# A change to a kernel

A Trainium2 kernel in raw Bass. Each change is traced through the code before it is run; then its result is given, and at the end why.

## The inputs

From the reference program:

~~~python
kernel_name = 'mk_conv_seq_d4_conv_nchw1024_r4_b827c9'
~~~

The reference program's inputs, by name, type and shape:

~~~text
x: float32 [1, 256, 32, 32]
L0_conv_mask: float32 [1, 4, 8, 8]
L0_conv_w1: float32 [64, 64, 1, 1]
L0_conv_w2: float32 [64, 16, 3, 3]
L0_conv_w3: float32 [256, 16, 1, 1]
L1_conv_w1: float32 [64, 256, 1, 1]
L1_conv_gn1_scale: float32 [64]
L1_conv_gn1_bias: float32 [64]
L1_conv_w_off: float32 [27, 64, 3, 3]
L1_conv_b_off: float32 [27]
L1_conv_w2: float32 [64, 64, 3, 3]
L1_conv_gn2_scale: float32 [64]
L1_conv_gn2_bias: float32 [64]
L1_conv_w3: float32 [256, 64, 1, 1]
L1_conv_gn3_scale: float32 [256]
L1_conv_gn3_bias: float32 [256]
L2_conv_w1: float32 [64, 256, 1, 1]
L2_conv_b1: float32 [64]
L2_conv_w_off: float32 [18, 64, 3, 3]
L2_conv_b_off: float32 [18]
L2_conv_w2: float32 [64, 64, 3, 3]
L2_conv_b2: float32 [64]
L2_conv_w3: float32 [256, 64, 1, 1]
L2_conv_b3: float32 [256]
L3_conv_theta_w: float32 [16, 256]
L3_conv_theta_b: float32 [16]
L3_conv_phi_w: float32 [16, 256]
L3_conv_phi_b: float32 [16]
L3_conv_g_w: float32 [16, 256]
L3_conv_g_b: float32 [16]
L3_conv_w_w: float32 [256, 16]
L3_conv_w_b: float32 [256]
L3_conv_bn_gamma: float32 [256]
L3_conv_bn_beta: float32 [256]
~~~

## The kernel

This version passes the check below. Parts that the changes do not touch are left out, as marked.

~~~python
from contextlib import ExitStack
import concourse.bass as bass
from concourse import mybir
F32 = mybir.dt.float32
F32R = mybir.dt.float32r
I32 = mybir.dt.int32
ALU = mybir.AluOpType
ACT = mybir.ActivationFunctionType
P = 128
C = 256
CT = C // P
H = W = 32
N = H * W
HALF = N // 2
TILES = N // P
ROWS = P // W
HID = 64
TAPS = 9
DENSE = 3
# ... lines 20 to 22 left out
PARTS = [(0, 4), (4, GTAPS)]
PART_PAIRS = [range(0, 2), range(2, PAIRS)]
UNITS = len(PARTS) * TILES
# ... lines 26 to 37 left out
GROUPS0 = 4
G0 = HID // GROUPS0
D = 16
# ... lines 41 to 44 left out
FIRST = [("w1c", CT * G0), ("w1m", CT * GROUPS0), ("mask", 64), ("w2c", TAPS * G0),
         ("w2m", GROUPS0), ("w3c", HID), ("w3m", GROUPS0), ("ident", P)]
SECOND = [("g2", P), ("g8", P), ("base", 3 * TILES * TAPS), ("dbase", 3 * CHUNKS), ("sel", 3 * DENSE), ("ramp", W + P),
          ("b1w1", CT * HID), ("b1off", TAPS * 27), ("b1boff", 27), ("b1w2", PAIRS * HID), ("b1wd", DENSE * HID), ("b1w3", C),
          ("gn1s", 1), ("gn1b", 1), ("gn2s", 1), ("gn2b", 1), ("gn3s", CT), ("gn3b", CT),
          ("b2w1", CT * HID), ("b2off", TAPS * 18), ("b2boff", 18), ("b2w2", PAIRS * HID), ("b2wd", DENSE * HID), ("b2w3", C),
          ("b2b1", 1), ("b2b2", 1), ("b2b3", CT),
# ... lines 52 to 57 stand in the diff
B_OFF = 4
B_V = 0
B_V2 = 7
B_D = [4, 5]
B_Y = 6
# ... lines 63 to 65 left out
def conv_chain(nc, x_in, first_in, second_in, wb_in, out):
    with ExitStack() as ctx:
        def sb(name, shape, dt=F32):
            return ctx.enter_context(nc.sbuf_tensor(name, shape, dt))
        def sem(name):
            return ctx.enter_context(nc.semaphore(name))
        x0 = sb("x0", [P, CT, N])
        x1 = sb("x1", [P, CT, N])
        x2 = sb("x2", [P, CT, N])
        x3 = x1
# ... lines 76 to 78 left out
        fld = {}
        for tile, fields in ((first, FIRST), (second, SECOND)):
            at = 0
            for name, n in fields:
                fld[name] = tile[:, at:at + n]
                at += n
        ident = fld["ident"]
        mask_x = sb("mask_x", [HID, 8, W])
# ... lines 87 to 100 stand in the diff
        low = sb("low", [P, 2, TILES * TAPS])
        row_y = sb("row_y", [P, TILES * TAPS])
        dist = sb("dist", [P, 2, TILES * TAPS])
# ... lines 104 to 116 left out
        V = sb("V", [P, TILES, 2, HID])
        V2 = sb("V2", [P, TILES, HID])
        VS = sb("VS", [P, DENSE, HID])
# ... lines 120 to 122 left out
        hat_x = sb("hat_x", [P, DENSE, N])
# ... lines 124 to 128 left out
        st = sb("st", [P, CT, 2, 6])
        mv = sb("mv", [P, CT, 2])
        gm = sb("gm", [P, CT, 2])
        var = sb("var", [P, CT])
        rstd = sb("rstd", [P, CT])
        sc = sb("sc", [P, CT])
        nb = sb("nb", [P, CT])
# ... lines 136 to 138 left out
        pgT = feat[0:2 * D]
        pg = sb("pg", [P, TILES, 2 * D])
        th = sb("th", [2 * D, N])
        mt = sb("mt", [D, D])
        at_w = sb("at_w", [D + 1, C])
        ps = ctx.enter_context(nc.psum_tensor("ps", [P, 8, 512], F32))
# ... lines 145 to 154 left out
        s_c1 = [sem(f"s_c1_{b}") for b in range(3)]
        s_pad = [sem(f"s_pad{b}") for b in range(3)]
# ... lines 157 to 162 left out
        s_c2 = [sem(f"s_c2_{b}") for b in range(3)]
        s_hid = [sem(f"s_hid{b}") for b in range(3)]
        s_c3 = [sem(f"s_c3_{b}") for b in range(3)]
        s_t = [sem(f"s_t{b}") for b in range(3)]
        s_xa = [sem(f"s_xa{b}") for b in range(3)]
        s_xd = [sem(f"s_xd{b}") for b in range(3)]
# ... lines 169 to 175 left out
        s_ftA, s_ftD = sem("s_ftA"), sem("s_ftD")
# ... lines 177 to 202 left out
        s_th, s_pgT = sem("s_th"), sem("s_pgT")
        s_mtm, s_mt, s_atm, s_at = sem("s_mtm"), sem("s_mt"), sem("s_atm"), sem("s_at")
        s_wy, s_out = sem("s_wy"), sem("s_out")
        s_finA, s_finD = sem("s_finA"), sem("s_finD")
        s_yo = [sem(f"s_yo{m}") for m in range(CT)]
# ... lines 208 to 213 stand in the diff
            return ap.rearrange("p (y x) -> p y x", x=W)
        def quarter(m, h):
            return ps[:, B_C3 + 2 * m + h, :]
        def chunks_at(u):
            return range(sum(BESIDE[:u]), sum(BESIDE[:u + 1]))
# ... lines 219 to 225 stand in the diff
        def turn(*which):
            return order.index(which) % len(B_D), order.index(which) // len(B_D)
# ... lines 228 to 230 left out
        def table_source(part):
            return (feat_t[:, part * TILES // 2:(part + 1) * TILES // 2]
                    .rearrange("p t s e -> p t (s e)"))
        @block.sync
        def _(sp):
# ... lines 236 to 238 left out
            sp.dma_start(at_w[D:D + 1, :], wb_in).then_inc(s_wb, 16)
            for b in range(2):
                sp.wait_ge(s_ftA, b + 1)
# ... lines 242 to 248 stand in the diff
        @block.gpsimd
        def _(pool):
# ... lines 251 to 254 left out
            pool.memset(feat[:, N:], 0.0).then_inc(s_const, 1)
            pool.memset(half_neg[:], -0.5).then_inc(s_const, 1)
            pool.memset(th[:], 1.0).then_inc(s_const, 1)
            def power(norm, p, m):
                pool.wait_ge(s_var, norm)
                pool.tensor_tensor(rstd[0:p, 0:m], var[0:p, 0:m], half_neg[0:p, 0:m],
                                   ALU.pow).then_inc(s_pow, 1)
            def gathers(b):
                pool.wait_ge(s_tab[b], 32)
                for t in range(TILES):
# ... lines 265 to 269 left out
                    for k in range(GTAPS):
                        n = t * TAPS + k
                        pool.indirect_dma_start(
# ... lines 273 to 281 stand in the diff
        @block.vector
        def _(dve):
            steps = [0]
            bias_steps = [0]
            def then(ins):
# ... lines 287 to 295 stand in the diff
                                                   op0=ALU.mult, op1=ALU.add)
                    ins.then_inc(s_mv, 1) if i == m - 1 else then(ins)
            def scale_bias(norm, p, m, mean, gamma, beta):
                then(dve.tensor_scalar(nb[0:p, 0:m], mean, -1.0, None, ALU.mult))
                dve.wait_ge(s_pow, norm)
                then(dve.tensor_tensor(sc[0:p, 0:m], rstd[0:p, 0:m], gamma, ALU.mult))
                for i in range(m):
                    dve.scalar_tensor_tensor(out=nb[0:p, i:i + 1], in0=nb[0:p, i:i + 1],
                                             scalar=sc[0:p, i:i + 1], in1=beta[:, i:i + 1],
# ... lines 305 to 307 left out
            def group_norm(norm, p, m, gamma, beta):
                dve.wait_ge(s_gm, norm)
                then(dve.tensor_copy(gm[0:p, 0:m, :],
                                     ps[0:p, B_OM, 0:2 * m].rearrange("p (m s) -> p m s", s=2)))
                for i in range(m):
                    then(dve.scalar_tensor_tensor(out=var[0:p, i:i + 1], in0=gm[0:p, i, 0:1],
                                                  scalar=gm[0:p, i, 0:1], in1=gm[0:p, i, 1:2],
                                                  op0=ALU.mult, op1=ALU.subtract))
                dve.tensor_scalar(var[0:p, 0:m], var[0:p, 0:m], -1.0, EPS, ALU.mult,
                                  ALU.add).then_inc(s_var, 1)
                scale_bias(norm, p, m, gm[0:p, 0:m, 0], gamma, beta)
            dve.wait_ge(s_first, 16)
            w1c = fld["w1c"].rearrange("p (t o) -> p t o", t=CT)
            w1m = fld["w1m"].rearrange("p (t g) -> p t g", t=CT)
            dve.tensor_tensor(w1bd[:], w1c[:, :, None, :].to_broadcast([P, CT, GROUPS0, G0]),
                              w1m[:, :, :, None].to_broadcast([P, CT, GROUPS0, G0]),
                              ALU.mult).then_inc(s_wbd, 1)
            then(dve.tensor_copy(mask_x[:].rearrange("p y (x r) -> p (y x) r", r=4),
                                 fld["mask"][0:HID, :, None].to_broadcast([HID, 64, 4])))
            then(dve.tensor_copy(mask[0:HID].rearrange("p (y r x) -> p y r x", r=4, x=W),
                                 mask_x[:, :, None, :].to_broadcast([HID, 8, 4, W])))
            w2c = fld["w2c"].rearrange("p (t o) -> p t o", t=TAPS)
            then(dve.tensor_tensor(w2bd, w2c[:, :, None, :].to_broadcast([P, TAPS, GROUPS0, G0]),
                                   fld["w2m"][:, None, :, None].to_broadcast([P, TAPS, GROUPS0, G0]),
                                   ALU.mult))
            w2 = w2bd.rearrange("p t g o -> p t (g o)")
# ... lines 334 to 341 stand in the diff
                dve.wait_ge(s_c1[0], h + 1)
                then(dve.tensor_tensor(half(m0[0:HID], h), ps[0:HID, B_C1 + h, :],
                                       half(mask[0:HID], h), ALU.mult))
                dve.scalar_tensor_tensor(out=half(m0[0:HID], h), in0=half(m0[0:HID], h), scalar=0.0,
                                         in1=half(mask[0:HID], h), op0=ALU.max,
                                         op1=ALU.mult).then_inc(s_masked, 1)
            dve.wait_ge(s_masked, 2)
            for h in range(2):
                dve.wait_ge(s_hi[0], h + 1)
                dve.tensor_tensor(split[HID:P, half_rows(h), 1:1 + W], as_rows(half(m0[0:HID], h)),
# ... lines 352 to 354 left out
            base = fld["base"].rearrange("p (a t k) -> p a t k", a=3, k=TAPS)
            dve.tensor_copy(sel[:].rearrange("p d a q -> p (d a) q"),
                            fld["sel"][:, :, None].to_broadcast([P, 3 * DENSE, P])).then_inc(s_sel, 1)
            dve.tensor_copy(ramp[:], fld["ramp"][0:1, :]).then_inc(s_sel, 1)
            dbase = fld["dbase"].rearrange("p (a d t) -> p a d t", a=3, d=DENSE)
            def offset_operands(b):
                bo = fld[f"b{b + 1}boff"].rearrange("p (a k) -> p a k", k=TAPS)
                dve.tensor_tensor(dbias[b][:, 0:3 - b], dbase[:, 0:3 - b],
                                  bo[:, 0:3 - b, GTAPS:, None].to_broadcast([P, 3 - b, DENSE, TILES]),
                                  ALU.add).then_inc(s_dbias, 1)
                n = (3 - b) * TAPS
                for a in range(3 - b):
                    dve.tensor_tensor(bias_pos[b][:, a], base[:, a],
                                      bo[:, a, None, :].to_broadcast([P, TILES, TAPS]),
                                      ALU.add).then_inc(s_bpos, 1)
                w = fld[f"b{b + 1}off"].rearrange("p (t o) -> p t o", o=n)
                then(dve.tensor_copy(offw[b][:, :, 0, 0:n], w))
                dve.tensor_tensor(offw[b][:, :, 1, 0:n], w, offw[b][:, :, 0, 0:n].bitcast(F32),
                                  ALU.subtract).then_inc(s_offw, 1)
            offset_operands(0)
            for h in range(2):
# ... lines 376 to 386 stand in the diff
            offset_operands(1)
            def split_image(b):
                for h in range(2):
                    rows = slice(1 + h * H // 2, 1 + (h + 1) * H // 2)
                    src = as_rows(half(feat, h))
                    dve.wait_ge(s_pad[b], h + 1)
                    hi = split[0:HID, rows, 1:1 + W]
                    dve.tensor_copy(hi, src).then_inc(s_hi[b], 1)
                    dve.wait_ge(s_hi[b], h + 1)
                    dve.tensor_tensor(split[HID:P, rows, 1:1 + W], src, hi.bitcast(F32),
                                      ALU.subtract).then_inc(s_lo[b], 1)
            def weigh(b):
                dve.wait_ge(s_V, 3 * b + 3)
                dve.tensor_scalar(V2[:].rearrange("p t e -> p (t e)"), ps[:, B_V2, :], -1.0, None,
                                  ALU.mult).then_inc(s_weigh, 1)
                dve.tensor_reduce(VS[:, 2], ps[:, B_V2, :].rearrange("p (t e) -> p e t", e=HID),
                                  mybir.AxisListType.X, ALU.add).then_inc(s_weigh, 1)
                dve.tensor_scalar(V[:].rearrange("p t d e -> p (t d e)"),
                                  ps[:, B_V:B_V + 2, :].rearrange("p h n -> p (h n)"), -1.0, None,
                                  ALU.mult).then_inc(s_weigh, 1)
                dve.tensor_reduce(VS[:, 0:2].rearrange("p d e -> p (d e)"),
                                  ps[:, B_V:B_V + 2, :].rearrange("p h (t e) -> p e (h t)", e=2 * HID),
                                  mybir.AxisListType.X, ALU.add).then_inc(s_weigh, 1)
            def sampling(b):
# ... lines 411 to 417 stand in the diff
                    dve.wait_ge(s_bpos, 5)
                for h in range(2):
                    om = (ps[:, B_OM + h, 0:TILES * SLOT]
                          .rearrange("p (t s o) -> p t s o", s=2, o=SLOT))
                    tiles = slice(h * TILES // 2, (h + 1) * TILES // 2)
                    n = slice(h * TILES // 2 * TAPS, (h + 1) * TILES // 2 * TAPS)
# ... lines 424 to 432 left out
                    then(dve.tensor_scalar(low[:, :, n], pos[:, 0:2, n], -0.5, 0.0, ALU.add, ALU.max))
# ... lines 434 to 450 left out
                if b == 0:
                    dve.wait_ge(s_sig, 1)
                    then(dve.tensor_tensor(hat_m[:], hat[:, :, 1, :],
                                           sig[:, None, :].to_broadcast([P, 2, TILES * TAPS]), ALU.mult))
# ... lines 455 to 457 left out
                dve.tensor_tensor(
                    w4, hx.rearrange("p r n -> p n r")[:, :, :, None].to_broadcast([P, TILES * TAPS, 2, 2]),
                    hy.rearrange("p r n -> p n r")[:, :, None, :].to_broadcast([P, TILES * TAPS, 2, 2]),
                    ALU.mult).then_inc(s_w4, 1)
                dve.wait_ge(s_w4, b + 1)
            def modulate(i):
                dve.wait_ge(s_hx, i + 1)
                for h in range(2):
                    n, count = turn(0, i, 2, h)
# ... lines 467 to 475 stand in the diff
                    if c % TILES == 0:
                        if b == 0:
# ... lines 478 to 482 left out
                        dve.wait_ge(s_dense, cd - SRING + 1)
                    dve.scalar_tensor_tensor(out=S[cd % SRING], in0=near_y[:, cd % HRING], scalar=1.0,
# ... lines 485 to 492 stand in the diff
                    done = b * UNITS + u
                    w = corner_w[:, (t * TAPS + k0) * CORNERS:(t * TAPS + k1) * CORNERS]
# ... lines 495 to 497 left out
                    dve.tensor_tensor(
# ... lines 499 to 501 left out
                        .to_broadcast([P, k1 - k0, CORNERS, HID]), ALU.mult).then_inc(s_gw, 1)
# ... lines 503 to 509 left out
                    dve.wait_ge(s_ga, done + 1)
                    if done >= 4:
# ... lines 512 to 532 stand in the diff
                                         scalar=sc[:, m:m + 1], in1=half(x1[:, m, :], h),
                                         op0=ALU.mult, op1=ALU.add).then_inc(s_t[1], 1)
            split_image(2)
            sampling(1)
            taps_and_corners(1)
            for q, (h, m) in enumerate(LAST_QUARTERS):
                if m:
                    dve.wait_ge(s_c3[2], q + 1)
                    dve.tensor_scalar(half(x3[:, m, :], h), quarter(m, h), fld["b2b3"][:, m:m + 1], 0.0,
                                      ALU.add, ALU.max).then_inc(s_xd[2], 1)
            for h in range(2):
                dve.wait_ge(s_pgm, h + 1)
                tiles = slice(h * TILES // 2, (h + 1) * TILES // 2)
                dve.tensor_tensor(pg[:, tiles], ps[:, B_OM + h, 0:TILES * D]
                                  .rearrange("p (t e) -> p t e", e=2 * D),
                                  fld["pgb"][:, None, :].to_broadcast([P, TILES // 2, 2 * D]),
                                  ALU.add).then_inc(s_pg, 1)
            dve.wait_ge(s_mtm, 1)
            dve.tensor_scalar(mt[:], ps[0:D, B_SMALL, 0:D], 1.0 / N, None, ALU.mult).then_inc(s_mt, 1)
            dve.wait_ge(s_atm, 1)
            dve.tensor_copy(at_w[0:D, :], ps[0:D, B_SMALL, 0:C]).then_inc(s_at, 1)
# ... lines 554 to 558 left out
            dve.tensor_scalar(var[:], mv[:, :, 1], EPS, None, ALU.add).then_inc(s_var, 1)
            scale_bias(4, P, CT, mv[:, :, 0], fld["bns"], fld["bnb"])
            for h in range(2):
# ... lines 562 to 565 left out
                dve.tensor_tensor(half(yo[:, 0, :], h), half(yo[:, 0, :], h), half(x3[:, 0, :], h),
                                  ALU.add).then_inc(s_yo[0], 1)
        @block.scalar
        def _(act):
# ... lines 570 to 573 left out
            for h in range(2):
                act.wait_ge(s_masked, h + 1)
                act.activation(split[0:HID, half_rows(h), 1:1 + W], as_rows(half(m0[0:HID], h)),
                               ACT.Copy).then_inc(s_hi[0], 1)
            for h in range(2):
# ... lines 579 to 595 stand in the diff
                    act.activation(half(om_sb, h), ps[0:2 * SLOT, B_OFF + h, :],
                                   ACT.Copy).then_inc(s_omA, 1)
                for h in range(2):
                    act.wait_ge(s_omA, 2 * b + h + 1)
                    act.activation(half(om_split[0:2 * SLOT], h), half(om_sb, h),
                                   ACT.Copy).then_inc(s_omhi, 1)
# ... lines 602 to 605 left out
                for r in range(2):
                    act.activation(absd[:, r], dist[:], ACT.Abs, bias=float(r)).then_inc(s_abs, 1)
                act.wait_ge(s_abs, 2 * b + 2)
                act.activation(hat[:], absd[:], ACT.Relu, scale=-1.0, bias=1.0).then_inc(s_hat, 1)
            def prepare_x(b, i):
# ... lines 611 to 615 left out
                for h in range(2):
                    n, count = turn(b, i, 0, h)
                    act.wait_ge(s_full[n], count + 1)
                    act.activation(half(near_x, h), ps[:, B_D[n], :], ACT.Abs,
                                   bias=dbias[b][:, 0, i, 0:1]).then_inc(s_free[n], 1)
# ... lines 621 to 623 left out
                act.activation(hat_x[:, i], near_x[:], ACT.Relu, scale=-1.0, bias=1.0).then_inc(s_hx, 1)
            def prepare_modulation(b, i):
                if i:
                    act.wait_ge(s_hxm, i)
                for h in range(2):
                    n, count = turn(b, i, 2, h)
                    act.wait_ge(s_full[n], count + 1)
                    act.activation(half(mod_x, h), ps[:, B_D[n], :], ACT.Sigmoid,
                                   bias=dbias[b][:, 2, i, 0:1]).then_inc(s_free[n], 1)
# ... lines 633 to 638 left out
            def chunk(b, c):
# ... lines 640 to 642 left out
                if cd >= HRING:
                    act.wait_ge(s_S, cd - HRING + 1)
                act.activation(near_y[:, cd % HRING], ps[:, B_Y:B_Y + 2, :].rearrange("p h n -> p (h n)"), ACT.Abs,
# ... lines 646 to 660 stand in the diff
                for u in range(UNITS):
                    for c in chunks_at(u + AHEAD):
                        chunk(b, c)
                    if u == UNITS - 1 and b:
                        hidden(0)
                    t, part = divmod(u, len(PARTS))
                    act.wait_ge(s_st, b * UNITS + u + 1)
                    q = PART_PAIRS[part]
                    act.activation(sT[:, t % 2, q.start:q.stop], ps[:, B_ST[part], 0:len(q) * P]
# ... lines 670 to 687 stand in the diff
            hidden(1)
            phi_g(0)
# ... lines 690 to 696 stand in the diff
                act.activation(half(yo[:, 0, :], h), quarter(0, h), ACT.Identity,
                               scale=sc[:, 0:1], bias=nb[:, 0:1]).then_inc(s_finA, 1)
                act.wait_ge(s_finD, h + 1)
                act.activation(half(yo[:, 1, :], h), half(yo[:, 1, :], h), ACT.Identity,
                               bias=nb[:, 1:2]).then_inc(s_yo[1], 1)
        @block.tensor
        def _(pe):
            def keep_clock(bank, n, operand=ident):
# ... lines 705 to 725 stand in the diff
                pe.matmul(ps[0:p, B_OM, 0:2 * m], matrix[0:p, 0:p],
                          mv[0:p, 0:m, :].rearrange("p m s -> p (m s)"),
                          start=True, stop=True).then_inc(s_gm, 1)
            def features(b):
                for t in range(TILES):
                    for side in range(2):
                        if t == 0 and side == 0:
                            pe.wait_ge(s_pad[b + 1], 1)
                        if t == TILES // 2 - 1 and side == 1:
# ... lines 735 to 741 stand in the diff
                keep_clock(7, IDLE[10 + b])
                pe.wait_ge(s_offw, b + 1)
                def to_pixels(h):
                    pe.wait_ge(s_omA, 2 * b + h + 1)
                    for t in range(TILES // 2):
                        om = pe.transpose(ps[:, B_OM + h, t * 2 * SLOT:(t + 1) * 2 * SLOT],
                                          half(om_sb, h)[:, t * P:(t + 1) * P],
                                          ident[0:2 * SLOT, 0:2 * SLOT])
                    om.then_inc(s_om, 1)
                for h in range(2):
                    for k in range(TAPS):
                        if h == 0 and k % 6 == 0:
                            pe.wait_ge(s_lo[b + 1], k // 6 + 1)
                        r = h * H // 2 + k // 3
                        om = pe.matmul(ps[:, B_OFF + h, :],
                                       offw[b][:, k].rearrange("p s o -> p (s o)"),
                                       split[:, r:r + H // 2, k % 3:k % 3 + W],
                                       start=(k == 0), stop=(k == TAPS - 1))
                        if h and k == 3:
                            to_pixels(0)
                    om.then_inc(s_omc, 1)
# ... lines 763 to 774 stand in the diff
                                       dense_weights[0:HID, 0:2 * HID], start=True, stop=True)
                    mm.then_inc(s_V, 1)
                if b:
                    pe.wait_ge(s_ny, CHUNKS)
                for t in range(TILES):
                    mm = pe.matmul(ps[:, B_V2, t * HID:(t + 1) * HID], feat[:, t * P:(t + 1) * P],
                                   dense_weights[0:HID, 2 * HID:], start=True, stop=True)
                mm.then_inc(s_V, 1)
                def positions(u):
                    for i, axis in prepared_at(u, b):
                        for h in range(2):
                            if axis == 1:
                                dst, full = ps[:, B_Y + h, :], s_y
# ... lines 788 to 791 left out
                            else:
                                n, count = turn(b, i, axis, h)
                                dst, full = ps[:, B_D[n], :], s_full[n]
                                if count:
                                    pe.wait_ge(s_free[n], count)
                            mm = pe.matmul(dst, sel[:, i, axis, :], half(om_split, h),
                                           start=True, stop=(axis == 2))
                            if axis < 2:
                                own = (ramp[:, None, 0:W] if axis == 0
                                       else ramp[:, h * H // 2:(h + 1) * H // 2, None])
                                mm = pe.matmul(dst, ramp[:, W:],
                                               own.to_broadcast([1, H // 2, W]),
                                               start=False, stop=True)
                            mm.then_inc(full, 1)
                def dense(c):
                    pe.wait_ge(s_S, b * CHUNKS + c + 1)
                    i, t = divmod(c, TILES)
                    if t == 0:
# ... lines 810 to 819 stand in the diff
                            mm.then_inc(s_c2[b + 1], 1)
                    mm.then_inc(s_dense, 1)
                def pairs(u):
                    return PART_PAIRS[u % 2]
                def contract(u):
# ... lines 825 to 831 stand in the diff
                if b == 0:
                    pe.wait_ge(s_sel, 2)
                pe.wait_ge(s_omlo, 2 * b + 2)
                positions(-1)
                def residual_at(u):
                    i = u - (UNITS - len(RESIDUAL))
                    return QUARTERS[sum(RESIDUAL[:i]):sum(RESIDUAL[:i + 1])] if i >= 0 else []
                for u in range(UNITS):
# ... lines 840 to 844 left out
                    done = b * UNITS + u
# ... lines 846 to 853 left out
                    for q in pairs(u):
                        mm = pe.transpose(ps[:, B_ST[part], q % 2 * P:(q % 2 + 1) * P],
                                          GS[:, t % 2, 2 * q:2 * q + 2, :].rearrange("p k e -> p (k e)"), ident)
                    mm.then_inc(s_st, 1)
# ... lines 858 to 863 left out
                contract(UNITS - 1)
            tpgw = fld["tpgw"].rearrange("p (t e) -> p t e", e=4 * D)
            def theta_phi_g(h):
# ... lines 867 to 873 stand in the diff
                pe.wait_ge(s_pgT, h + 1)
                for t in range(TILES // 2):
                    tr = pe.transpose(ps[:, B_OM + h, t * 2 * D:(t + 1) * 2 * D],
                                      half(pgT, h)[:, t * P:(t + 1) * P], ident[0:2 * D, 0:2 * D])
                tr.then_inc(s_pgm, 1)
# ... lines 879 to 882 left out
            for t in range(CT):
                pe.wait_ge(s_x[t], 16)
                for h in range(2):
                    mm = pe.matmul(ps[0:HID, B_C1 + h, :], w1bd[:, t].rearrange("p g o -> p (g o)"),
                                   half(x0[:, t, :], h), start=(t == 0), stop=(t == CT - 1))
                    if t == CT - 1:
                        mm.then_inc(s_c1[0], 1)
            residual(x0, QUARTERS[:3])
            pe.wait_ge(s_wbd, 2)
            for h in range(2):
                for k in range(TAPS):
# ... lines 894 to 896 left out
                    mm = pe.matmul(ps[:, B_OM + h, :], w2s[:, k].rearrange("p s o -> p (s o)"),
                                   split[:, r0:r0 + H // 2, k % 3:k % 3 + W],
                                   start=(k == 0), stop=(k == TAPS - 1))
                mm.then_inc(s_c2[0], 1)
            residual(x0, QUARTERS[3:])
            pe.wait_ge(s_wbd, 3)
            conv3(0, w3bd[:].rearrange("p g o -> p (g o)"), False)
# ... lines 904 to 917 stand in the diff
            conv1(2, fld["b2w1"].rearrange("p (t o) -> p t o", o=HID), x2, (s_xa[1], s_xd[1]))
            keep_clock(7, IDLE[7])
            features(1)
            deform(1, fld["b2w2"], fld["b2wd"])
# ... lines 922 to 930 left out
            for t in range(TILES):
                mm = pe.matmul(ps[0:D, B_SMALL, 0:D], pg[:, t, D:2 * D], pg[:, t, 0:D],
                               start=(t == 0), stop=(t == TILES - 1))
            mm.then_inc(s_mtm, 1)
            keep_clock(7, IDLE[15])
            pe.wait_ge(s_mt, 1)
            pe.matmul(ps[0:D, B_SMALL, 0:C], mt[:], fld["www"][0:D], start=True, stop=True).then_inc(s_atm, 1)
# ... lines 938 to 944 left out
def constants():
# ... lines 946 to 950 left out
    wm = np.zeros((P, GROUPS0), np.float32)
    wm[p, p % HID // G0] = 1
    k = np.arange(TAPS)
    base = np.zeros((P, 3, TILES, TAPS), np.float32)
    t = np.arange(TILES)[None, :, None]
    base[:, 0] = (p % W)[:, None, None] + k % 3 - 1 + 0 * t
    base[:, 1] = (p // W)[:, None, None] + ROWS * t + k // 3 - 1
    dbase = np.zeros((P, 3, DENSE, TILES), np.float32)
    dbase[:, 0] = (GTAPS + np.arange(DENSE))[None, :, None] % 3 - 1 - (p % W)[:, None, None]
    dbase[:, 1] = ((GTAPS + np.arange(DENSE))[None, :, None] // 3 - 1 - (p // W)[:, None, None]
                   - ROWS * np.arange(TILES)[None, None, :])
    sel = np.zeros((P, DENSE, 3), np.float32)
    for i in range(DENSE):
        for axis in range(3):
# ... lines 965 to 971 stand in the diff
    import numpy as np
    packed = np.zeros((P, width(fields)), np.float32)
    at = 0
    for name, n in fields:
        a = parts[name]
        a = a.reshape(a.shape[0], -1)
        packed[:a.shape[0], at:at + a.shape[1]] = a
        at += n
    return packed
def lay_out(i):
    import numpy as np
    def col(v):
        return v.reshape(-1, P).T
    def twice(v):
        return np.concatenate([v, v]).reshape(P, 1)
    def taps(w):
        return np.tile(w.reshape(w.shape[0], HID, TAPS).transpose(1, 2, 0), (2, 1, 1))
    def channels(w):
        return w.reshape(w.shape[0], CT, P).transpose(2, 1, 0)
    def dense(w):
        return w.reshape(HID, HID, TAPS)[:, :, GTAPS:].transpose(1, 2, 0)
# ... lines 993 to 998 stand in the diff
    w1 = i["L0_conv_w1"].reshape(CT, 2, G0, HID).transpose(1, 3, 0, 2).reshape(P, CT * G0)
    m = i["L0_conv_mask"].reshape(GROUPS0, 64)
    w3 = i["L0_conv_w3"].reshape(GROUPS0, HID, G0).transpose(0, 2, 1).reshape(HID, HID)
    w2 = taps(i["L0_conv_w2"].reshape(GROUPS0, G0, G0, 3, 3).transpose(1, 0, 2, 3, 4)
# ... lines 1003 to 1019 stand in the diff
        "pgb": rows(np.concatenate([i["L3_conv_phi_b"], i["L3_conv_g_b"]])),
        "thb": i["L3_conv_theta_b"].reshape(D, 1),
        "www": i["L3_conv_w_w"].T, "bns": col(i["L3_conv_bn_gamma"]), "bnb": col(i["L3_conv_bn_beta"]),
    })
    return {"x": i["x"].reshape(CT, P, N), "first": pack(FIRST, parts), "second": pack(SECOND, parts),
            "w_b": i["L3_conv_w_b"].reshape(1, C)}
def kernel(**inputs):
    import numpy as np
    import concourse.bacc as bacc
    from concourse.bass_utils import run_bass_kernel_spmd as run
    arrays = {f"in_{k}": np.ascontiguousarray(v)
              for k, v in lay_out({k: np.asarray(v) for k, v in inputs.items()}).items()}
    nc = bacc.Bacc("TRN2", target_bir_lowering=False, num_devices=1)
    args = [nc.dram_tensor(k, a.shape, mybir.dt.from_np(a.dtype), kind="ExternalInput").ap()
# ... lines 1034 to 1038 left out
~~~

## The check

Each version is built for the chip and then run in the instruction-level simulator with its race detector on. The run must end, and the outputs must be finite and agree with the reference within bounds. A version can fail by a data race, a semaphore race, a deadlock, NaN or inf, wrong values, a read of memory that it has not written, or a refusal by the build. The simulator fills memory that was never written with NaN and refuses most reads of bytes that still belong to an earlier tile.

## Change 1, to the kernel above

~~~diff
--- before.py
+++ after.py
@@ -52,6 +52,8 @@
           ("tpgw", CT * 4 * D), ("pgb", 2 * D), ("thb", 1), ("www", C),
           ("bns", CT), ("bnb", CT)]
 B_C1 = 0
+B_FT = [1, 0]
+B_TPG = [1, 0]
 B_OM = 2
 B_ST = [2, 3]
 B_SMALL = 3
@@ -87,14 +89,14 @@
         mask = sb("mask", [P, N])
         w1bd = sb("w1bd", [P, CT, GROUPS0, G0])
         w2s = sb("w2s", [P, TAPS, 2, HID], F32R)
-        w3bd = sb("w3bd", [HID, GROUPS0, HID])
+        w3bd = sb("w3bd", [P, GROUPS0, HID])
         feat = sb("feat", [HID, N + W])
         split = sb("split", [P, PW, PW], F32R)
         offw = [sb(f"offw{b}", [P, TAPS, 4, SLOT], F32R) for b in range(2)]
         om_sb = sb("om_sb", [2 * SLOT, N])
         om_split = sb("om_split", [P, N], F32R)
         m0 = sb("m0", [P, N])
-        hid = 3 * [sb("hid", [HID, N])]
+        hid = 3 * [sb("hid", [P, HALF])]
         feat_t = sb("feat_t", [P, TILES, 2, HID])
         bias_pos = [sb(f"bias_pos{b}", [P, 3, TILES, TAPS]) for b in range(2)]
         pos = sb("pos", [P, 3, TILES * TAPS])
@@ -208,6 +210,8 @@
         block = ctx.enter_context(nc.Block())
         def half(ap, h):
             return ap[:, h * HALF:(h + 1) * HALF]
+        def side(h):
+            return slice(h * HID, (h + 1) * HID)
         def half_rows(h):
             return slice(1 + h * H // 2, 1 + (h + 1) * H // 2)
         def as_rows(ap):
@@ -219,7 +223,8 @@
         def prepared_at(u, b):
             return [(i, axis) for i in range(DENSE) for axis in range(3 - b)
                     if PREPARE[i][axis] == u]
-        QUARTERS = [(h, m) for h in range(2) for m in range(CT)]
+        QUARTERS = [(h, m) for m in range(CT) for h in range(2)]
+        OUT_QUARTERS = [(h, m) for h in range(2) for m in range(CT)]
         LAST_QUARTERS = [(0, 1), (0, 0), (1, 0), (1, 1)]
         order = [(b, i, axis, h) for b in range(2) for i in range(DENSE)
                  for axis in range(0, 3 - b, 2) for h in range(2)]
@@ -242,7 +247,7 @@
                 sp.dma_start(table_rows(table[b], 0), table_source(0)).then_inc(s_tab[b], 16)
                 sp.wait_ge(s_ftD, b + 1)
                 sp.dma_start(table_rows(table[b], 1), table_source(1)).then_inc(s_tab[b], 16)
-            for h, m in QUARTERS:
+            for h, m in OUT_QUARTERS:
                 sp.wait_ge(s_yo[m], h + 1)
                 sp.dma_start(half(out[m], h), half(yo[:, m, :], h)).then_inc(s_out, 16)
             sp.wait_ge(s_out, 16 * len(QUARTERS))
@@ -273,9 +278,9 @@
                             out=G[:, done % RING, k, :], out_offset=None, in_=table[b],
                             in_offset=bass.IndirectOffsetOnAxis(ap=idx[b][:, n:n + 1], axis=1),
                         ).then_inc(s_gather[b][t][int(k >= PARTS[1][0])], 16)
-            power(1, HID, 1)
+            power(1, P, 1)
             gathers(0)
-            power(2, HID, 1)
+            power(2, P, 1)
             power(3, P, CT)
             gathers(1)
             power(4, P, CT)
@@ -287,9 +292,9 @@
                 steps[0] += 1
                 ins.then_inc(s_d, 1)
                 dve.wait_ge(s_d, steps[0])
-            def channel_stats(norm, p, m):
+            def channel_stats(p, m, parts):
                 for i in range(m):
-                    then(dve.bn_aggr(mv[0:p, i, :], st[0:p, i, :, :].rearrange("p a b -> p (a b)")))
+                    then(dve.bn_aggr(mv[0:p, i, :], st[0:p, i, 0:parts, :].rearrange("p a b -> p (a b)")))
                 for i in range(m):
                     ins = dve.scalar_tensor_tensor(out=mv[0:p, i, 1:2], in0=mv[0:p, i, 0:1],
                                                    scalar=mv[0:p, i, 0:1], in1=mv[0:p, i, 1:2],
@@ -334,8 +339,8 @@
             then(dve.tensor_copy(w2s[:, :, 0], w2))
             dve.tensor_tensor(w2s[:, :, 1], w2, w2s[:, :, 0].bitcast(F32),
                               ALU.subtract).then_inc(s_wbd, 1)
-            dve.tensor_tensor(w3bd[:], fld["w3c"][0:HID, None, :].to_broadcast([HID, GROUPS0, HID]),
-                              fld["w3m"][0:HID, :, None].to_broadcast([HID, GROUPS0, HID]),
+            dve.tensor_tensor(w3bd[:], fld["w3c"][:, None, :].to_broadcast([P, GROUPS0, HID]),
+                              fld["w3m"][:, :, None].to_broadcast([P, GROUPS0, HID]),
                               ALU.mult).then_inc(s_wbd, 1)
             dve.wait_ge(s_const, 6)
             for h in range(2):
@@ -376,11 +381,11 @@
                 dve.wait_ge(s_low, h + 1)
                 then(dve.tensor_tensor(half(m0[0:HID], h), ps[0:HID, B_OM + h, :],
                                        half(m0[0:HID], h), ALU.add))
-                dve.scalar_tensor_tensor(out=half(hid[0], h), in0=half(m0[0:HID], h), scalar=0.0,
+                dve.scalar_tensor_tensor(out=hid[0][side(h)], in0=half(m0[0:HID], h), scalar=0.0,
                                          in1=half(mask[0:HID], h), op0=ALU.max,
                                          op1=ALU.mult).then_inc(s_hid[0], 1)
             for q, (h, m) in enumerate(QUARTERS):
-                if m:
+                if h:
                     dve.wait_ge(s_c3[0], q + 1)
                     dve.tensor_scalar(half(x1[:, m, :], h), quarter(m, h), 0.0, None,
                                       ALU.max).then_inc(s_xd[0], 1)
@@ -411,7 +416,7 @@
                 axes = 3 - b
                 dve.wait_ge(s_tr, 2 * b + 2)
                 dve.tensor_copy(feat_t[:, TILES // 2:].rearrange("p j s e -> p (j s e)"),
-                                ps[:, B_C1 + 1, :]).then_inc(s_ftD, 1)
+                                ps[:, B_FT[1], :]).then_inc(s_ftD, 1)
                 if b:
                     dve.wait_ge(s_w4, 1)
                 if not b:
@@ -467,9 +472,6 @@
                     dve.wait_ge(s_free[n], count + 1)
                 dve.tensor_tensor(hat_x[:, i], hat_x[:, i], mod_x[:], ALU.mult).then_inc(s_hxm, 1)
                 dve.wait_ge(s_hxm, i + 1)
-            def hidden_stats(h):
-                dve.wait_ge(s_c2[1], h + 1)
-                then(dve.bn_stats(st[0:HID, 0, h, :], ps[0:HID, B_C1 + h, :]))
             def taps_and_corners(b):
                 def product(c):
                     cd = b * CHUNKS + c
@@ -485,8 +487,6 @@
                                              in1=hat_x[:, c // TILES], op0=ALU.min,
                                              op1=ALU.mult).then_inc(s_S, 1)
                 for u in range(UNITS):
-                    if u == UNITS - 1 and not b:
-                        hidden_stats(0)
                     chunks = list(chunks_at(u + 1))
                     t, part = divmod(u, len(PARTS))
                     k0, k1 = PARTS[part]
@@ -512,21 +512,21 @@
                         dve.wait_ge(s_st, done - 3)
                     dve.tensor_tensor(GS[:, t % 2, k0:k1], GA[:, 0, k0:k1], GA[:, 1, k0:k1],
                                       ALU.add).then_inc(s_gs, 1)
-            for h in range(2):
-                dve.wait_ge(s_c1[1], h + 1)
-                then(dve.bn_stats(st[0:HID, 0, h, :], ps[0:HID, B_C1 + h, :]))
-            channel_stats(1, HID, 1)
-            group_norm(1, HID, 1, fld["gn1s"][0:HID], fld["gn1b"][0:HID])
+            dve.wait_ge(s_c1[1], 1)
+            then(dve.bn_stats(st[:, 0, 0, :], ps[:, B_C1, :]))
+            channel_stats(P, 1, 1)
+            group_norm(1, P, 1, fld["gn1s"], fld["gn1b"])
             split_image(1)
             sampling(0)
             taps_and_corners(0)
-            hidden_stats(1)
-            channel_stats(2, HID, 1)
-            group_norm(2, HID, 1, fld["gn2s"][0:HID], fld["gn2b"][0:HID])
+            dve.wait_ge(s_c2[1], 2)
+            then(dve.bn_stats(st[:, 0, 0, :], ps[:, B_C1, :]))
+            channel_stats(P, 1, 1)
+            group_norm(2, P, 1, fld["gn2s"], fld["gn2b"])
             for q, (h, m) in enumerate(QUARTERS):
                 dve.wait_ge(s_c3[1], q + 1)
                 then(dve.bn_stats(st[:, m, h, :], quarter(m, h)))
-            channel_stats(3, P, CT)
+            channel_stats(P, CT, 2)
             group_norm(3, P, CT, fld["gn3s"], fld["gn3b"])
             for h, m in QUARTERS:
                 dve.scalar_tensor_tensor(out=half(x2[:, m, :], h), in0=quarter(m, h),
@@ -579,17 +579,18 @@
                 act.wait_ge(s_c2[0], h + 1)
                 act.activation(half(m0[0:HID], h), ps[HID:P, B_OM + h, :], ACT.Copy).then_inc(s_low, 1)
             for q, (h, m) in enumerate(QUARTERS):
-                if not m:
+                if not h:
                     act.wait_ge(s_c3[0], q + 1)
                     act.activation(half(x1[:, m, :], h), quarter(m, h), ACT.Relu).then_inc(s_xa[0], 1)
             def features(b, scale, bias):
-                for h in range(2):
-                    act.wait_ge(s_c1[b], h + 1)
-                    act.activation(half(feat, h), ps[0:HID, B_C1 + h, :], ACT.Relu,
-                                   scale=scale, bias=bias).then_inc(s_pad[b], 1)
+                act.wait_ge(s_c1[b], 1)
+                for h in range(2):
+                    act.activation(half(feat, h), ps[side(h), B_C1, :], ACT.Relu,
+                                   scale=1.0 if scale is None else scale[side(h), 0:1],
+                                   bias=bias[side(h), 0:1]).then_inc(s_pad[b], 1)
             def sampling(b):
                 act.wait_ge(s_tr, 2 * b + 1)
-                act.activation(feat_t[:, 0:TILES // 2].rearrange("p j s e -> p (j s e)"), ps[:, B_C1, :],
+                act.activation(feat_t[:, 0:TILES // 2].rearrange("p j s e -> p (j s e)"), ps[:, B_FT[0], :],
                                ACT.Copy).then_inc(s_ftA, 1)
                 for h in range(2):
                     act.wait_ge(s_omc, 2 * b + h + 1)
@@ -646,15 +647,15 @@
                                bias=dbias[b][:, 1, c // TILES, c % TILES:c % TILES + 1]).then_inc(s_ny, 1)
             def hidden(h):
                 act.wait_ge(s_c2[2], h + 1)
-                act.activation(half(hid[2], h), ps[0:HID, B_C1 + h, :], ACT.Relu,
-                               bias=fld["b2b2"][0:HID]).then_inc(s_hid[2], 1)
+                act.activation(hid[2][side(h)], ps[side(h), B_C1, :], ACT.Relu,
+                               bias=fld["b2b2"][side(h)]).then_inc(s_hid[2], 1)
             def result(h):
                 act.wait_ge(s_c3[2], LAST_QUARTERS.index((h, 0)) + 1)
                 act.activation(half(x3[:, 0, :], h), quarter(0, h), ACT.Relu,
                                bias=fld["b2b3"][:, 0:1]).then_inc(s_xa[2], 1)
             def phi_g(h):
                 act.wait_ge(s_tpg, h + 1)
-                act.activation(half(pgT, h), ps[2 * D:4 * D, B_C1 + h, :], ACT.Copy).then_inc(s_pgT, 1)
+                act.activation(half(pgT, h), ps[2 * D:4 * D, B_TPG[h], :], ACT.Copy).then_inc(s_pgT, 1)
             def samples(b):
                 act.wait_ge(s_dbias, 2)
                 prepare(b, -1)
@@ -670,18 +671,17 @@
                                    .rearrange("p (q n) -> p q n", n=P), ACT.Copy).then_inc(s_sT, 1)
                     prepare(b, u)
             act.wait_ge(s_sb, 1)
-            features(1, sc[0:HID, 0:1], nb[0:HID, 0:1])
+            features(1, sc, nb)
             sampling(0)
             samples(0)
             act.wait_ge(s_sb, 2)
-            for h in range(2):
-                act.activation(half(hid[1], h), ps[0:HID, B_C1 + h, :], ACT.Relu,
-                               scale=sc[0:HID, 0:1], bias=nb[0:HID, 0:1]).then_inc(s_hid[1], 1)
+            act.activation(hid[1][:], ps[:, B_C1, :], ACT.Relu,
+                           scale=sc[:, 0:1], bias=nb[:, 0:1]).then_inc(s_hid[1], 2)
             for q, (h, m) in enumerate(QUARTERS):
                 act.wait_ge(s_t[1], q + 1)
                 act.activation(half(x2[:, m, :], h), half(x2[:, m, :], h), ACT.Relu,
-                               bias=nb[:, m:m + 1]).then_inc(s_xd[1] if m else s_xa[1], 1)
-            features(2, 1.0, fld["b2b1"][0:HID])
+                               bias=nb[:, m:m + 1]).then_inc(s_xd[1] if h else s_xa[1], 1)
+            features(2, None, fld["b2b1"])
             sampling(1)
             samples(1)
             result(0)
@@ -690,7 +690,7 @@
             result(1)
             phi_g(1)
             for h in range(2):
-                act.activation(half(th[0:D], h), ps[0:D, B_C1 + h, :], ACT.Identity,
+                act.activation(half(th[0:D], h), ps[0:D, B_TPG[h], :], ACT.Identity,
                                bias=fld["thb"][0:D]).then_inc(s_th, 1)
             act.wait_ge(s_sb, 1 + 1 + CT + CT)
             for h in range(2):
@@ -705,21 +705,20 @@
                 for _ in range(n):
                     pe.matmul(ps[:, bank, 0:P], operand, operand, start=True, stop=True)
             def conv1(b, weights, src, ready):
-                m = weights.shape[2]
-                for h in range(2):
-                    for t in range(CT):
-                        pe.wait_ge(ready[t], h + 1)
-                        mm = pe.matmul(ps[0:m, B_C1 + h, :], weights[:, t, :], half(src[:, t, :], h),
+                for t in range(CT):
+                    for h in range(2):
+                        pe.wait_ge(ready[h], t + 1)
+                        mm = pe.matmul(ps[side(h), B_C1, :], weights[:, t, :], half(src[:, t, :], h),
                                        start=(t == 0), stop=(t == CT - 1))
-                    mm.then_inc(s_c1[b], 1)
+                mm.then_inc(s_c1[b], 1)
             def residual(src, quarters):
                 for h, m in quarters:
                     pe.matmul(quarter(m, h), ident, half(src[:, m, :], h), start=True, stop=False)
             def conv3(b, weights, start):
-                for h in range(2):
-                    pe.wait_ge(s_hid[b], h + 1)
-                    for m in range(CT):
-                        pe.matmul(quarter(m, h), weights[:, m * P:(m + 1) * P], half(hid[b], h),
+                pe.wait_ge(s_hid[b], 2)
+                for m in range(CT):
+                    for h in range(2):
+                        pe.matmul(quarter(m, h), weights[side(h), m * P:(m + 1) * P], hid[b][side(h)],
                                   start=start, stop=True).then_inc(s_c3[b], 1)
             def group_stats(norm, p, m, matrix):
                 pe.wait_ge(s_mv, norm)
@@ -735,7 +734,7 @@
                             pe.wait_ge(s_pad[b + 1], 2)
                         at = t % (TILES // 2) * P + side * HID
                         first_col = t * P + side * W
-                        tr = pe.transpose(ps[:, B_C1 + t // (TILES // 2), at:at + HID],
+                        tr = pe.transpose(ps[:, B_FT[t // (TILES // 2)], at:at + HID],
                                           feat[:, first_col:first_col + P], ident[0:HID, 0:HID])
                     if t % (TILES // 2) == TILES // 2 - 1:
                         tr.then_inc(s_tr, 1)
@@ -763,12 +762,12 @@
                 to_pixels(1)
             def last_conv3(h, m):
                 pe.wait_ge(s_hid[2], h + 1)
-                pe.matmul(quarter(m, h), fld["b2w3"][0:HID, m * P:(m + 1) * P], half(hid[2], h),
+                pe.matmul(quarter(m, h), fld["b2w3"][side(h), m * P:(m + 1) * P], hid[2][side(h)],
                           start=False, stop=True).then_inc(s_c3[2], 1)
             def deform(b, weights, dense_weights):
                 w = weights.rearrange("p (q o) -> p q o", o=HID)
                 for h in range(2):
-                    pe.wait_ge(s_ftD if h else s_ftA, b + 1)
+                    pe.wait_ge(s_ftA if h else s_ftD, b + 1)
                     for t in range(4):
                         mm = pe.matmul(ps[:, B_V + h, t * P:(t + 1) * P],
                                        feat[:, (4 * h + t) * P:(4 * h + t + 1) * P],
@@ -810,10 +809,10 @@
                         if c == 0:
                             pe.wait_ge(s_weigh, 4 * b + 4)
                         for h in range(2):
-                            pe.matmul(ps[0:HID, B_C1 + h, :], VS[:, i, :], half(hat_x[:, i], h),
+                            pe.matmul(ps[side(h), B_C1, :], VS[:, i, :], half(hat_x[:, i], h),
                                       start=(c == 0), stop=False)
                     for h in range(2):
-                        mm = pe.matmul(ps[0:HID, B_C1 + h, :], V2[:, t, :] if i == 2 else V[:, t, i, :],
+                        mm = pe.matmul(ps[side(h), B_C1, :], V2[:, t, :] if i == 2 else V[:, t, i, :],
                                        half(S[(b * CHUNKS + c) % SRING], h), start=False,
                                        stop=(c == CHUNKS - 1 and h == 0))
                         if c == CHUNKS - 1 and h == 0:
@@ -825,7 +824,7 @@
                     t = u // len(PARTS)
                     pe.wait_ge(s_sT, b * UNITS + u + 1)
                     for q in pairs(u):
-                        mm = pe.matmul(ps[0:HID, B_C1 + t // 4, t % 4 * P:(t % 4 + 1) * P], w[:, q, :],
+                        mm = pe.matmul(ps[side(t // 4), B_C1, t % 4 * P:(t % 4 + 1) * P], w[:, q, :],
                                        sT[:, t % 2, q], start=False, stop=(u == UNITS - 1 and q == PAIRS - 1))
                     if u == UNITS - 1:
                         mm.then_inc(s_c2[b + 1], 1)
@@ -867,7 +866,7 @@
                 first = [m for half_of, m in LAST_QUARTERS if half_of == h]
                 for i in first:
                     pe.wait_ge(s_xd[2] if i else s_xa[2], h + 1)
-                    mm = pe.matmul(ps[0:4 * D, B_C1 + h, :], tpgw[:, i, :], half(x3[:, i, :], h),
+                    mm = pe.matmul(ps[0:4 * D, B_TPG[h], :], tpgw[:, i, :], half(x3[:, i, :], h),
                                    start=(i == first[0]), stop=(i == first[-1]))
                 mm.then_inc(s_tpg, 1)
             def phi_g_to_pixels(h):
@@ -904,14 +903,14 @@
             pe.wait_ge(s_second, 16)
             conv1(1, fld["b1w1"].rearrange("p (t o) -> p t o", o=HID), x1, (s_xa[0], s_xd[0]))
             keep_clock(7, IDLE[1])
-            group_stats(1, HID, 1, fld["g2"])
+            group_stats(1, P, 1, fld["g2"])
             keep_clock(7, IDLE[2])
             features(0)
             deform(0, fld["b1w2"], fld["b1wd"])
             keep_clock(7, IDLE[3])
-            group_stats(2, HID, 1, fld["g2"])
+            group_stats(2, P, 1, fld["g2"])
             keep_clock(7, IDLE[4])
-            conv3(1, fld["b1w3"][0:HID], True)
+            conv3(1, fld["b1w3"], True)
             keep_clock(0, IDLE[5])
             group_stats(3, P, CT, fld["g8"])
             keep_clock(0, IDLE[6])
@@ -965,7 +964,7 @@
             sel[np.arange(4) * SLOT + axis * TAPS + GTAPS + i, i, axis] = 1
     ramp = np.concatenate([np.arange(W), np.ones(P)])[None].astype(np.float32)
     return {"w1m": w1m, "w2m": wm, "w3m": wm, "ident": np.eye(P, dtype=np.float32),
-            "g2": np.kron(np.eye(P // 2), np.full((2, 2), 1 / 2)).astype(np.float32),
+            "g2": np.kron(np.ones((2, 2)), np.kron(np.eye(HID // 2), np.full((2, 2), 1 / 4))).astype(np.float32),
             "g8": np.kron(np.eye(P // 8), np.full((8, 8), 1 / 8)).astype(np.float32),
             "base": base, "dbase": dbase, "sel": sel, "ramp": ramp}
 def pack(fields, parts):
@@ -993,6 +992,8 @@
     def pairs(w):
         w = w.reshape(HID, HID, TAPS).transpose(2, 1, 0)[:GTAPS]
         return w.reshape(PAIRS, P, HID).transpose(1, 0, 2)
+    def both(w):
+        return np.concatenate([w.reshape(C, HID).T, w.reshape(C, HID).T])
     def rows(v):
         return np.broadcast_to(v.reshape(1, -1), (P, v.size))
     xy = [2 * k + 1 for k in range(TAPS)] + [2 * k for k in range(TAPS)]
@@ -1003,17 +1004,17 @@
               .reshape(G0, HID, 3, 3))
     parts = dict(constants())
     parts.update({
-        "w1c": w1, "mask": np.tile(np.repeat(m, G0, 0), (2, 1)), "w2c": w2, "w3c": w3,
+        "w1c": w1, "mask": np.tile(np.repeat(m, G0, 0), (2, 1)), "w2c": w2, "w3c": np.concatenate([w3, w3]),
         "b1w1": channels(i["L1_conv_w1"].reshape(HID, C)), "b1off": taps(i["L1_conv_w_off"]),
         "b1boff": rows(i["L1_conv_b_off"]), "b1w2": pairs(i["L1_conv_w2"]),
         "b1wd": dense(i["L1_conv_w2"]), "b2wd": dense(i["L2_conv_w2"]),
-        "b1w3": i["L1_conv_w3"].reshape(C, HID).T,
+        "b1w3": both(i["L1_conv_w3"]),
         "gn1s": twice(i["L1_conv_gn1_scale"]), "gn1b": twice(i["L1_conv_gn1_bias"]),
         "gn2s": twice(i["L1_conv_gn2_scale"]), "gn2b": twice(i["L1_conv_gn2_bias"]),
         "gn3s": col(i["L1_conv_gn3_scale"]), "gn3b": col(i["L1_conv_gn3_bias"]),
         "b2w1": channels(i["L2_conv_w1"].reshape(HID, C)), "b2off": taps(i["L2_conv_w_off"][xy]),
         "b2boff": rows(i["L2_conv_b_off"][xy]), "b2w2": pairs(i["L2_conv_w2"]),
-        "b2w3": i["L2_conv_w3"].reshape(C, HID).T,
+        "b2w3": both(i["L2_conv_w3"]),
         "b2b1": twice(i["L2_conv_b1"]), "b2b2": twice(i["L2_conv_b2"]), "b2b3": col(i["L2_conv_b3"]),
         "tpgw": channels(np.concatenate([i["L3_conv_theta_w"], i["L3_conv_theta_w"],
                                          i["L3_conv_phi_w"], i["L3_conv_g_w"]])),
~~~

### Trace

1. Hunks in order.
- `B_FT = [1, 0]`, `B_TPG = [1, 0]`: banks for the feature transposes and theta/phi/g.
- `w3bd` grows to 128 partitions; `hid` becomes [128, 512].
- `side(h)` is partitions 0:64 or 64:128.
- `QUARTERS` becomes m-outer; `OUT_QUARTERS` keeps the old order for output DMA.
- `power(1/2, P, 1)`; `channel_stats(p, m, parts)`.
- The `w3bd` product, the block-0 `hid` write, and the x1 engine split by h instead of m.
- DVE `sampling` reads `B_FT[1]`; `hidden_stats` is removed; norms 1 and 2 run on 128 partitions.
- ACT `features`, `sampling`, `hidden`, `phi_g`, the `hid[1]` activation with increment 2, and theta.
- PE `conv1`, `conv3`, transposes, `last_conv3`, V waits, dense, contract, tpg, group stats.
- Host: `g2`, `both`, doubled `w3c`.

2. PSUM layout of conv1. `pe.matmul(ps[side(h), B_C1, :], ...)` runs (t,h) = (0,0),(0,1),(1,0),(1,1), with start on t=0. Does the start of (0,1) erase the bits of (0,0), so that (1,0) overwrites? The Trainium skill's PSUM page gives the cleared region as the bank times the 32-partition quadrants written. h=0 covers quadrants 0–1 and h=1 quadrants 2–3, so (1,0) and (1,1) add to their own sums. An output at partition 64 with 64 columns is an aligned column tile.

3. conv1 waits. `pe.wait_ge(ready[h], t + 1)`. Block 0 gives h=0 to ACT (`s_xa[0]`) and h=1 to DVE (`s_xd[0]`); each passes m=0 then m=1, so value t+1 means x1[:, t] of that half. In block 1 both semaphores come from ACT's queue, again m=0 before m=1. `s_c1[b]` now rises once, and both visible readers for b=1,2 wait for 1. The separate b=0 code still raises it twice and is read with h+1.

4. conv3 order. PE emits (m,h) = (0,0),(0,1),(1,0),(1,1). `QUARTERS` as (h,m) is (0,0),(1,0),(0,1),(1,1), the same sequence, so `q + 1` on `s_c3` names the right bank. Weights and `hid` both use `side(h)`, rows 0:64 or 64:128. Each h writes its own bank, so different row tiles do not meet in one bank.

5. Who writes rows 64:128 of each new operand? `w3c` is `np.concatenate([w3, w3])`; `wm[p, p % HID // G0]` already fills 128 rows. `both` doubles b1w3 and b2w3. gn1, gn2, b2b1 and b2b2 come through `twice`. In `hid[0]`, h=1 writes 64:128 from m0[0:64] and mask[0:64]; both inputs start in the same quadrant. The shifted output has the form already used for `split[HID:P, ...]`. conv3 waits for both halves: `pe.wait_ge(s_hid[b], 2)`.

6. Group statistics. One `bn_stats` covers 512 columns on 128 partitions, and `bn_aggr` takes six numbers with parts=1. Then mv is (mean, E[x²]) per half. `g2` is kron of ones(2,2) with a 64×64 matrix whose diagonal holds 2×2 blocks of 1/4: output p sums two paired channels on both sides, four equal-count terms. Scale and bias therefore come out identical on p and p+64. Norm 3 uses parts=2 and fills `st[:, m, h, :]` for all four quarters. Norm 4's statistics lines are left out; its printed line takes `mv[:, :, 1]` as variance.

7. ACT `features`. `s_c1[b]` at 1 follows the last matmul, and MATMULs complete in program order. Input, `scale[side(h), 0:1]` and bias share partitions; output is feat[0:64], a shift of the kind in `ps[HID:P, B_OM + h, :]` into `m0[0:HID]`. For b=2, scale is 1.0.

8. Transposes. t=0..3 go to bank 1 while ACT may still read bank 0. Could t=4 enter bank 0 before ACT's second read? At t=3, side=1 PE waits `s_pad[b + 1]` for 2, before t=4. The loop variable `side` is local to PE's `features`, which never calls the helper. ACT then reads bank 1 at `s_tr` 2b+1 and DVE bank 0 at 2b+2.

9. V matmuls: h=0 writes bank 0 and waits `s_ftD`, its reader; h=1 writes bank 1 and waits `s_ftA`. The swap matches. In block 1, bank 1 is reused by transposes after block 0's `weigh`, which PE awaited through `s_weigh` 4.

10. Dense and contract. c=0 waits `s_weigh` 4b+4, then starts both sides; later writes have start=False. t=0..3 contracts into side 0, t=4..7 into side 1, with unchanged columns. Contract(0) relative to dense(0) lies partly in omitted loop lines; the printed edit keeps their order and only moves the second half from bank 1 to partitions 64:128.

11. `hidden(0)` in block 1: after `s_c2[2]` reaches 1, ACT reads ps[0:64, 0] while PE may still write ps[64:128, 0]. Is that a bank conflict? The Trainium skill's PSUM page measures different quadrants of one bank as clean and restricts only bank × quadrant. No partition is shared. This is the riskiest new overlap; a check by whole bank would object. Block 0's `hidden_stats(0)` is gone, and DVE there waits `s_c2[1]` for 2, reached only at the final contract.

12. `hid[1]`: the ACT write increments by 2 and conv3 waits for 2. Is the increment legal? The Trainium skill's overview says compute semaphores go by 1, which leaves a doubt about the builder; no printed line shows a refusal. Reuse: `hid[2]` follows ACT's waits on `s_t[1]`, which DVE raises after all `s_c3[1]`, so conv3(1) has finished reading. `keep_clock(0, IDLE[5])` follows conv3's wait for `s_hid[1]`, hence ACT's read of bank 0.

13. tpg. h=0 writes bank 1, whose last reader was `weigh(1)`, awaited by `s_weigh` 8; ACT may still be reading bank 0 for `hidden(1)`. h=1 writes bank 0 only after x3's second half, which needs last_conv3 and `s_hid[2]` at 2. `phi_g` and theta read the same `B_TPG[h]`.

14. Residual order in block 1 becomes banks 4,5,6,7 if `B_C3` is 4. Is bank 5 reached too early? Its x positions are read before `hat_x[:, 2]`, needed by products c≥16 that PE awaits through `s_S`. The guard lines at 840–844 are left out, so exact placement stays unproved. The output loop uses `OUT_QUARTERS` with `s_yo[m]` at h+1, and `len(QUARTERS)` is still 4.

15. No printed line yields a fault. Remaining doubts are the increment of 2, quadrant-level treatment in the checker, and the omitted residual guards. The riskiest access, ACT's read of side 0 beside PE's write of side 1, is closed by `ps[side(h), B_C1, :]` with the wait on `s_c2[2]`. The forecast is that the version should pass.

Verdict before the run: it passes the check (chance of passing: 77 in 100).

### Result

The version passed the check. It also gave the right result on a Trainium2 chip.

## Why change 1 passed

A near version read memory that it had not written, or went out of bounds:

~~~text
RuntimeError: Attempt to read data for sbuf tensor rstd (id: 58) accessed memory that's partially uninitialized
~~~

From that version to this one:

~~~diff
--- before.py
+++ after.py
@@ -53,4 +53,5 @@
           ("bns", CT), ("bnb", CT)]
 B_C1 = 0
+B_FT = [1, 0]
 B_TPG = [1, 0]
 B_OM = 2
@@ -278,7 +279,7 @@
                             in_offset=bass.IndirectOffsetOnAxis(ap=idx[b][:, n:n + 1], axis=1),
                         ).then_inc(s_gather[b][t][int(k >= PARTS[1][0])], 16)
-            power(1, HID, 1)
+            power(1, P, 1)
             gathers(0)
-            power(2, HID, 1)
+            power(2, P, 1)
             power(3, P, CT)
             gathers(1)
@@ -416,5 +417,5 @@
                 dve.wait_ge(s_tr, 2 * b + 2)
                 dve.tensor_copy(feat_t[:, TILES // 2:].rearrange("p j s e -> p (j s e)"),
-                                ps[:, B_C1 + 1, :]).then_inc(s_ftD, 1)
+                                ps[:, B_FT[1], :]).then_inc(s_ftD, 1)
                 if b:
                     dve.wait_ge(s_w4, 1)
@@ -590,5 +591,5 @@
             def sampling(b):
                 act.wait_ge(s_tr, 2 * b + 1)
-                act.activation(feat_t[:, 0:TILES // 2].rearrange("p j s e -> p (j s e)"), ps[:, B_C1, :],
+                act.activation(feat_t[:, 0:TILES // 2].rearrange("p j s e -> p (j s e)"), ps[:, B_FT[0], :],
                                ACT.Copy).then_inc(s_ftA, 1)
                 for h in range(2):
@@ -734,5 +735,5 @@
                         at = t % (TILES // 2) * P + side * HID
                         first_col = t * P + side * W
-                        tr = pe.transpose(ps[:, B_C1 + t // (TILES // 2), at:at + HID],
+                        tr = pe.transpose(ps[:, B_FT[t // (TILES // 2)], at:at + HID],
                                           feat[:, first_col:first_col + P], ident[0:HID, 0:HID])
                     if t % (TILES // 2) == TILES // 2 - 1:
@@ -767,5 +768,5 @@
                 w = weights.rearrange("p (q o) -> p q o", o=HID)
                 for h in range(2):
-                    pe.wait_ge(s_ftD if h else s_ftA, b + 1)
+                    pe.wait_ge(s_ftA if h else s_ftD, b + 1)
                     for t in range(4):
                         mm = pe.matmul(ps[:, B_V + h, t * P:(t + 1) * P],
~~~

The riskiest spot is the move of norms 1 and 2 from 64 to 128 partitions, because their chain crosses engines. `group_norm(1, P, 1, ...)` writes `var[0:p, 0:m]` on DVE. Pool's `power` writes `rstd[0:p, 0:m]`, and DVE's `scale_bias` then reads `rstd[0:p, 0:m]` into `sc`. Each side takes its own `p`, and `dve.wait_ge(s_pow, norm)` orders the write before the read but says nothing of its extent.

`power(1, P, 1)` and `power(2, P, 1)` make Pool write all 128 rows. Its inputs are complete: `group_norm` fills `var` on 128 rows, and `pool.memset(half_neg[:], -0.5)` covers the whole tile.

The near version kept `power(1, HID, 1)`, so only rows 0 to 63 of `rstd` were written before a 128-row read. The message names `rstd` as partially uninitialized. The reading instruction is not named; it is likely the `sc` multiply of norm 1, the first reader of that range. Norm 3's `power(3, P, CT)` comes too late to help.

The deciding rule here, that every byte of `rstd` that DVE reads must have been written, comes from the stated check and the message. In the kernel before the change, `HID` stood on both sides, so the extents matched.

The trace in hindsight. The forecast was right. The trace lists `power(1/2, P, 1)` in step 1 and never follows it: step 5 asks who writes rows 64:128 but omits `rstd`, and step 6 derives scale and bias for both halves without its Pool writer. Steps 2, 6, 8 and 11 close the other main risks. The pass and the chip run settle step 12's doubt about an increment of 2 and step 11's about different quadrants of one bank, for this kernel. Step 14 guessed `B_C3` and rested on left-out guards; step 10 also leaned on omitted loop lines.

To carry over. When a change widens the partition range of a computation that passes through a helper on another engine, compare the range argument at every call on both engines. A semaphore wait orders the write but does not show that it covers the rows read.
